# A change to a kernel

A Trainium2 kernel in raw Bass. Each change is traced through the code before it is run; then its result is given, and at the end why.

## The inputs

The reference program's inputs, by name, type and shape:

~~~text
L0_attn_x: float32 [4, 512, 128]
L0_attn_Wq: float32 [128, 128]
L0_attn_bq: float32 [128]
L0_attn_Wk: float32 [128, 128]
L0_attn_bk: float32 [128]
L0_attn_Wv: float32 [128, 256]
L0_attn_bv: float32 [256]
L0_attn_Wg: float32 [128, 256]
L0_attn_bg: float32 [256]
L0_attn_Wo: float32 [256, 128]
L0_attn_bo: float32 [128]
L0_ffn_wqkv: float32 [2, 128, 1536]
L0_ffn_q_scale: float32 [2, 64]
L0_ffn_k_scale: float32 [2, 64]
L0_ffn_wo: float32 [2, 512, 128]
L0_ffn_ln_g: float32 [2, 128]
L0_ffn_ln_b: float32 [2, 128]
L0_ffn_w1: float32 [2, 128, 682]
L0_ffn_b1: float32 [2, 682]
L0_ffn_w2: float32 [2, 341, 128]
L0_ffn_b2: float32 [2, 128]
L1_attn_Wk: float32 [128, 128]
L1_attn_Wq: float32 [128, 128]
L1_attn_Wv: float32 [128, 128]
L1_attn_Wo: float32 [128, 128]
L1_attn_bo: float32 [128]
L1_attn_kln_g: float32 [8]
L1_attn_kln_b: float32 [8]
L1_attn_qln_g: float32 [8]
L1_attn_qln_b: float32 [8]
L1_ffn_w1_w: float32 [512, 128]
L1_ffn_w1_s: float32 [512]
L1_ffn_w2_w: float32 [512, 128]
L1_ffn_w2_s: float32 [512]
L1_ffn_h1_w: float32 [512, 512]
L1_ffn_h1_s: float32 [512]
L1_ffn_h2_w: float32 [512, 512]
L1_ffn_h2_s: float32 [512]
L1_ffn_w3_w: float32 [128, 512]
L1_ffn_w3_s: float32 [128]
~~~

## The kernel

This version passes the check below. Parts that the changes do not touch are left out, as marked.

~~~python
from contextlib import ExitStack
import concourse.bass as bass
from concourse import mybir
ALU = mybir.AluOpType
ACT = mybir.ActivationFunctionType
F32 = mybir.dt.float32
F32R = mybir.dt.float32r
I32 = mybir.dt.int32
BF16 = mybir.dt.bfloat16
AX = mybir.AxisListType.X
P = 128
S = 512
NT = 4
G = 8
D = 128
# ... lines 16 to 22 left out
    at, out = 0, {}
# ... lines 24 to 34 left out
ROWS, ROWS_WIDTH = offsets(
    [("bvg1", 512), ("bo1", D), ("b2_0", D), ("b2_1", D), ("bo3", D), ("s3", D),
     ("g3", 256), ("b3", 256), ("qs0", 256), ("qs1", 256)])
CONSTS, CONSTS_WIDTH = offsets(
    [("ident", 128), ("rot1", 4 * S), ("headmask", 4), ("statemask", H1 * (V1 + 1)), ("chunkdecay", 1),
# ... lines 40 to 45 left out
def build(nc, x, wts, rows, consts, out):
    with ExitStack() as ctx:
        def sb(name, shape, dt=F32):
            return ctx.enter_context(nc.sbuf_tensor(name, shape, dt))
        def sem(name):
            return ctx.enter_context(nc.semaphore(name))
        W = sb("weights", [P, WEIGHTS_WIDTH])
        R = sb("rowconsts", [P, ROWS_WIDTH])
        C = sb("consts_sb", [P, CONSTS_WIDTH])
        xM = sb("x_tokens", [P, G, D])
        xi = sb("x_inner", [P, G, D])
        hT = sb("x_features", [P, 2, S + 1])
# ... lines 58 to 63 stand in the diff
        vareps = sb("vareps", [P, 4])
        rstd = sb("rstd", [P, 4])
        qS = sb("q_strips", [P, 2, S], F32R)
        qS2 = sb("q_strips_shifted", [P, 2, S], F32R)
        kS = sb("k_strips", [P, 3, S], F32R)
        later_bf = sb("later_bf", [P, P], BF16)
        gb3 = sb("gain_bias3", [P, 512])
        neg3 = sb("negmax3", [P, 16], F32R)
        ARENA = 23000
        STAGING = 22800
        arena = sb("arena", [P, ARENA])
# ... lines 75 to 84 left out
        def c_(name):
            a, n = CONSTS[name]
            return C[:, a:a + n]
        ident = c_("ident")
        VW = H1 * (V1 + 1)
        a1 = carve([("v", G * 512), ("scaled", 4 * S), ("qx", 4 * S), ("PT", 2 * 2048), ("qT", 2 * S), ("kT", 2 * S),
                    ("kM", 2 * S), ("state", 2 * 512), ("gap", 64), ("gate", G * 256), ("small2", 344),
                    ("statetmp", VW), ("on", 512), ("sq", 256), ("cg", 512), ("y", 512), ("yT", 512), ("oE", 1024),
                    ("z", 256), ("den", 16), ("ss", 16), ("gvar", 32), ("grstd", 32)])
# ... lines 94 to 106 left out
        z1 = a1["z"].rearrange("p (i d) -> p i d", i=2)
        gvar1 = a1["gvar"].rearrange("p (i d) -> p i d", i=2)
        grstd1 = a1["grstd"].rearrange("p (i d) -> p i d", i=2)
        qx1 = [a1[n].rearrange("p (c s) -> p c s", c=4) for n in ("qx", "scaled")]
        x_in = a1["PT"][:, 0:G * D].rearrange("p (g d) -> p g d", g=G)
        PT1 = a1["PT"].rearrange("p (i h d) -> p i h d", i=2, h=H1)
# ... lines 113 to 119 stand in the diff
        straight2 = a2["qk"][:, 2048:3072]
        swapped2 = a2["qk"][:, 3072:4096]
        gel2 = a2["qk"][:, 0:1024].rearrange("p (i d) -> p i d", i=2)
        hh2 = a2["qk"][:, 1024:4096].rearrange("p (b k s) -> p b k s", b=2, k=3)
        qT2 = a2["qT"].rearrange("p (i m d) -> p i m d", i=2, m=4)
        sm2 = a2["sm"].rearrange("p (i h j) -> p i h j", i=2, h=H2)
        PT2 = a2["PT"].rearrange("p (i h j) -> p i h j", i=2, h=H2)
        vA2 = a2["vA"].rearrange("p (i h d) -> p i h d", i=4, h=H2)
        vS2 = a2["vS"].rearrange("p (i h d) -> p i h d", i=4, h=H2)
        o2 = a2["o"].rearrange("p (i h d) -> p i h d", i=2, h=H2)
        oT2 = a2["oT"].rearrange("p (i m d) -> p i m d", i=2, m=4)
        hn2 = a2["hn"].rearrange("p (i d) -> p i d", i=2)
        ss2 = a2["ss"].rearrange("p (i d) -> p i d", i=2)
        rn2 = a2["rn"].rearrange("p (i d) -> p i d", i=2)
        a3 = carve([("QS", G * S), ("PT0", 4 * S), ("PT1", 4 * S), ("PT2", 2 * S), ("KS", G * S), ("vp", G * S),
                    ("oS", 512), ("oN", G * D), ("cen", 1024), ("sq", 512), ("z", 256), ("ss", 32), ("t", 128),
                    ("rs", 128), ("mx", 32), ("r", 16)])
# ... lines 137 to 145 left out
        rs3 = a3["rs"].rearrange("p (i d) -> p i d", i=NT)
        var3 = a3["z"][:, 0:128].rearrange("p (i d) -> p i d", i=NT)
        mx3 = a3["mx"].rearrange("p (i t h) -> p i t h", i=2, t=NT)
# ... lines 149 to 153 left out
        banks = ctx.enter_context(nc.psum_tensor("bank", [P, 8 * 512], F32))
# ... lines 155 to 167 left out
        EARLY, BETWEEN, RESULTS, ENDING = range(4)
        cleared = {when: [] for when in (EARLY, BETWEEN, RESULTS, ENDING)}
        def counter(name, when=EARLY):
            s = sem(name)
            cleared[when].append(s)
            return s
        stored = sem("stored")
        x_first = [counter(f"x_first{b}") for b in range(2)]
        xi_free = counter("xi_free")
        tables_ready = counter("tables_ready")
        dve_step = counter("dve_step", ENDING)
        pool_step = counter("pool_step")
        pe_xT, xT_ready = counter("pe_xT", BETWEEN), counter("xT_ready", BETWEEN)
        var_ready, rstd_ready = counter("var_ready", ENDING), counter("rstd_ready", ENDING)
        xM_ready = counter("xM_ready", BETWEEN)
        (pe_qk1, qk1_scaled, qkT_ready, pe_vg, gate_pre, gate_ready, pe_kM, kM_ready, ones_ready, pads1_ready,
         xb1_ready, qx_ready, pe_sc, PT1_ready, pe_o1, oE_ready, pe_back, pe_kv, state_ready, on_ready, gvar_ready,
         grstd_ready, cg_ready, y_ready, pe_yT, yT_ready, pe_wo1, z1_ready) = (counter(n) for n in (
# ... lines 186 to 189 left out
        (pads_ready, pe_hT, hT_ready, pe_q, pe_k, pe_v, sq_ready, ss_ready, rn_ready, qn_ready, swapped_ready,
         rot_ready, q_rotated, q_ready, pe_qT, pe_kT, qT_ready, kk_ready, vA_ready, pe_S, shift_ready, P_ready, pe_PT,
         PT2_ready, pe_O, o_ready, pe_oT, oT_ready, pe_wo2, xa_ready, pe_hs, hs_kept, hn_ready, pe_wg, pe_wa, gel_ready,
         hh_ready, xb2_ready, pe_w2, xf_ready) = (counter(n) for n in (
             "pads_ready", "pe_hT", "hT_ready", "pe_q", "pe_k", "pe_v", "sq_ready", "ss_ready", "rn_ready",
             "qn_ready", "swapped_ready", "rot_ready", "q_rotated", "q_ready", "pe_qT", "pe_kT", "qT_ready", "kk_ready", "vA_ready",
# ... lines 196 to 201 stand in the diff
         pe_B, E_ready, pe_V, oS_ready, pe_oS, oN_ready, pe_oN, oNT_ready, pe_wo3, z3_ready) = (counter(n) for n in (
             "strips_blank", "centred3", "pe_qkv3", "cen3_ready", "sq3_ready", "ss3_read", "v3_ready", "scaled3",
             "affine3", "affine_step", "strips_ready", "pe_qS", "pe_kS", "qS_ready", "kS_ready", "pe_A", "mx_ready",
             "negmax_ready", "pe_qS2", "qS2_ready", "pe_B", "E_ready", "pe_V", "oS_ready", "pe_oS", "oN_ready",
             "pe_oN", "oNT_ready", "pe_wo3", "z3_ready"))
        xb3_ready = counter("xb3_ready")
        hi_placed = counter("hi_placed")
        kept3 = counter("kept3")
        shifted3 = counter("shifted3")
        pe_f1, pe_f2, silu_ready, h0_ready = (counter(n, BETWEEN) for n in ("pe_f1", "pe_f2", "silu_ready", "h0_ready"))
        pe_h1, h1_ready, pe_h2, h2_ready = (counter(n, RESULTS) for n in ("pe_h1", "h1_ready", "pe_h2", "h2_ready"))
        pe_w3, w3s_ready, out_ready = (counter(n, ENDING) for n in ("pe_w3", "w3s_ready", "out_ready"))
# ... lines 214 to 216 left out
        def take(pe, key, until, bank=None):
# ... lines 218 to 279 left out
        LN1, LN2, LN3, LN4 = 0, 8, 32, 40
# ... lines 281 to 285 left out
        def tile(t):
            return slice(1 + t * P, 1 + (t + 1) * P)
        block = ctx.enter_context(nc.Block())
        @block.tensor
        def _(pe):
            def transposes(bank, sources, n=None):
                for i, src in enumerate(sources):
                    mm = pe.transpose(bank[:, i * P:(i + 1) * P], src, ident)
                return mm
            def features(c, b, ready, count, bank=None, src=xM):
                bank = take(pe, ("xT", c), [(xT_ready, c + 1)], bank=bank)
                pe.wait_ge(ready, count)
                transposes(bank, [src[:, 4 * b + t, :] for t in range(NT)]).then_inc(pe_xT, 1)
# ... lines 299 to 310 left out
            def retention():
# ... lines 312 to 329 left out
                def scores(g):
# ... lines 331 to 333 left out
                    for r in range(4):
                        bank = take(pe, ("sc", g, r), [(PT1_ready, 4 * g + r + 1)], bank=r)
                        rows = slice(32 * r, 32 * r + 32)
                        pe.matmul(bank[:].rearrange("p (c q) -> p c q", c=4), kT1[rows, b, t * P:(t + 1) * P],
                                  qx1[b][rows, :, t * P:(t + 1) * P], start=True, stop=True).then_inc(pe_sc, 1)
                def outputs(g):
# ... lines 340 to 344 left out
                    if t:
                        pe.wait_ge(state_ready, 3 * b + t)
                        for r in range(4):
                            pe.matmul(bank[:, r * P:(r + 1) * P], state[:, b, 4 * r:4 * r + 4, :],
                                      qT1[:, b, t * P:(t + 1) * P], start=(r == 0), stop=False, skip_group_check=True)
                    for r in range(4):
                        pe.wait_ge(PT1_ready, 4 * g + r + 1)
                        for c in range(4):
                            mm = pe.matmul(bank[32 * c:32 * c + 32, r * P:(r + 1) * P], v1[:, g, 4 * r + c, :],
                                           PT1[:, g % 2, 4 * r + c, :], start=(t == 0 and r == 0), stop=(r == 3),
                                           skip_group_check=True)
# ... lines 356 to 366 left out
                for b in range(2):
                    features(b, b, x_first[b], 16, bank=BANK1["xT"][b], src=x_in)
# ... lines 369 to 372 left out
                scores(0)
                values_gates(1)
                key_tokens(1)
                for s in range(1, G + 1):
                    if s < G:
                        scores(s)
# ... lines 379 to 384 left out
            def window_layer(l):
                src = xM if l == 0 else xi
                def window_features(b):
# ... lines 388 to 393 left out
                    transposes(bank, [src[:, 4 * b + j, :] for j in range(NT)]).then_inc(pe_hT, 1)
                for s in range(G + 5):
# ... lines 396 to 415 left out
                    if 0 <= g < G:
# ... lines 417 to 419 left out
                        mm = pe.matmul(bank[:, 0:64], c_("shift"), xi[:, g, 64:P], start=True, stop=(g % NT == 0))
                        if g % NT:
                            mm = pe.matmul(bank[:, 0:64], c_("carry"), xi[:, g - 1, 64:P], start=False, stop=True)
# ... lines 423 to 456 left out
                    if 0 <= g < G:
                        n = G * l + g
                        pe.wait_ge(qT_ready, n + 1)
                        pe.wait_ge(kk_ready, n + 1)
                        first = 0 if g % NT == 0 else 1
                        if n == 0:
                            pe.wait_ge(tables_ready, 1)
# ... lines 464 to 472 stand in the diff
                                for w in range(2):
                                    mm = pe.matmul(bank[64 * w:64 * w + 64, m * P:(m + 1) * P],
                                                   qT2[rows, g % 2, m, 64 * w:64 * w + 64],
                                                   kk2[rows, g % 2, m, 64 * w:64 * w + P],
                                                   start=False, stop=True, skip_group_check=True)
# ... lines 478 to 530 left out
            def normed(l, g):
# ... lines 532 to 536 left out
                pe.wait_ge(hn_ready, n + 1)
                mm = pe.transpose(held(("hT", i))[:, t * P:(t + 1) * P], hn2[:, g % 2, :], ident)
                mm.then_inc(pe_hT, 1)
            def causal():
# ... lines 541 to 550 left out
                def strip_sources(src, u):
                    b, quad = divmod(u, 4)
                    return [src[:, 4 * b + t, 4 * quad:4 * quad + 4, :].rearrange("p h r -> p (h r)")
# ... lines 554 to 573 left out
                def masked(bank, col):
                    return pe.matmul(bank[:, col:col + P], ident_bf[:], later_bf[:],
                                     start=False, stop=True, skip_group_check=True)
                def first_pass(fills):
                    for f in fills:
# ... lines 579 to 583 left out
                        for n in range(2):
                            rows = slice(64 * p + 32 * n, 64 * p + 32 * n + 32)
                            for t, at in A_GROUPS[group]:
                                pe.matmul(psum[2 * i + n][:, at:at + (t + 1) * P], qS[rows, u % 2, t * P:(t + 1) * P],
                                          kS[rows, u % 3, 0:(t + 1) * P], start=(at == 0), stop=False,
                                          skip_group_check=True)
# ... lines 590 to 595 left out
                def second_pass(fills):
                    for f in fills:
# ... lines 598 to 601 left out
                        for n in range(2):
                            rows = slice(64 * p + 32 * n, 64 * p + 32 * n + 32)
# ... lines 604 to 730 left out
        def _(dve):
            steps = [0]
            def link(ins):
                steps[0] += 1
                ins.then_inc(dve_step, 1)
# ... lines 736 to 742 left out
            def norm_apply(k, dst, src):
                dve.wait_ge(rstd_ready, k + 1)
                return dve.tensor_scalar(dst, src, meanvar[:, k % 4, 0:1], rstd[:, k % 4:k % 4 + 1],
                                         ALU.subtract, ALU.mult)
# ... lines 747 to 754 left out
            def residual(g):
# ... lines 756 to 759 left out
                dve.tensor_tensor(z1[:, g % 2, :], held(("wo1", g))[:, 0:P], xi[:, g, :], ALU.add)\
# ... lines 761 to 763 left out
            def retention_normed(g):
                norm_apply(LN1 + g, xM[:, g, :], z1[:, g % 2, :]).then_inc(xM_ready, 1)
            def retention():
# ... lines 767 to 769 left out
                def projected(b):
                    for kind in range(4):
# ... lines 772 to 775 left out
                        dve.scalar_tensor_tensor(out=scaled1[:, kind, :], in0=held(("qk1", i))[:],
                                                 scalar=w_("bqk1")[:, kind:kind + 1],
                                                 in1=c_("rot1")[:, kind * S:(kind + 1) * S],
                                                 op0=ALU.add, op1=ALU.mult).then_inc(qk1_scaled, 1)
                def values_gates(b):
                    for t in range(NT):
                        g = 4 * b + t
                        dve.wait_ge(pe_vg, g + 1)
                        dve.tensor_tensor(v1[:, g, :, 0:V1],
                                          held(("vg", g))[:, 0:256].rearrange("p (h d) -> p h d", h=H1),
                                          r_("bvg1")[:, 0:256].rearrange("p (h d) -> p h d", h=H1), ALU.add)
                        dve.tensor_tensor(gate1[:, g, :], held(("vg", g))[:, 256:512], r_("bvg1")[:, 256:512],
                                          ALU.add).then_inc(gate_pre, 1)
                def masked(g):
# ... lines 790 to 793 left out
                    for c in range(4):
                        dve.wait_ge(pe_sc, 4 * g + c + 1)
                        dve.tensor_tensor(PT1[:, g % 2, 4 * c:4 * c + 4, :],
                                          held(("sc", g, c))[:].rearrange("p (h j) -> p h j", h=4),
                                          c_("causal1").unsqueeze(1).to_broadcast([P, 4, P]), ALU.mult)\
                            .then_inc(PT1_ready, 1)
                def update_state(g):
# ... lines 801 to 805 left out
                    mask = c_("statemask").rearrange("p (h d) -> p h d", h=H1)
                    if t == 0:
                        dve.tensor_tensor(kept, fresh, mask, ALU.mult).then_inc(state_ready, 1)
                    else:
                        link(dve.tensor_tensor(tmp, fresh, mask, ALU.mult))
                        dve.wait_ge(pe_o1, g)
                        dve.scalar_tensor_tensor(out=kept, in0=kept, scalar=c_("chunkdecay"),
                                                 in1=tmp, op0=ALU.mult, op1=ALU.add).then_inc(state_ready, 1)
                def normalise(g):
# ... lines 815 to 819 left out
                    total, minus = o[:, :, V1:V1 + 1], a1["ss"].unsqueeze(2)
                    link(dve.tensor_scalar(minus, total, -1.0, None, ALU.mult))
# ... lines 822 to 825 left out
                    dve.tensor_tensor(on1[:, g % 2], o[:, :, 0:V1], den.to_broadcast([P, H1, V1]), ALU.mult)\
                        .then_inc(on_ready, 1)
                    dve.wait_ge(on_ready, g + 1)
                    link(dve.tensor_tensor(sq1[:], on1[:, g % 2], on1[:, g % 2], ALU.mult))
                    link(dve.tensor_reduce(a1["ss"], sq1[:], AX, ALU.add))
                    if g >= 2:
                        dve.wait_ge(grstd_ready, g - 1)
                    dve.tensor_scalar(gvar1[:, g % 2, :], a1["ss"], 1.0 / V1, EPS, ALU.mult, ALU.add)\
# ... lines 834 to 851 left out
            def gated_hidden(l, b, kb):
# ... lines 853 to 855 left out
                dve.scalar_tensor_tensor(out=hh2[0:K, b, kb, :], in0=held(("wa", i))[0:K, :],
                                         scalar=w_(f"b1_{l}")[0:K, kb:kb + 1], in1=gel2[0:K, i % 2, :],
                                         op0=ALU.add, op1=ALU.mult).then_inc(hh_ready, 1)
            def window_layer(l):
                src = xM if l == 0 else xi
# ... lines 861 to 864 left out
                first = LN2 + G * l
                def shifted_stats(g):
                    n = G * l + g
                    dve.wait_ge(pe_hs, n + 1)
                    if n >= 2:
                        dve.wait_ge(pe_hT, hn_seen(n - 2))
                    dve.tensor_copy(hn2[:, g % 2, 64:P], held(("hs", n))[:, 0:64]).then_inc(hs_kept, 1)
# ... lines 872 to 883 stand in the diff
                    if g < G:
                        n = G * l + g
                        t = g % NT
                        if n < 3:
                            residual(G - 3 + n)
                        if n < 4:
# ... lines 890 to 893 left out
                        link(dve.tensor_reduce(ss2[:, g % 2, :], sq2.rearrange("p (h d) -> p h d", d=D2),
                                               AX, ALU.add))
# ... lines 896 to 900 left out
                        for i, name in enumerate("qk"):
# ... lines 902 to 904 left out
                            dve.tensor_tensor(plain, raw, table2[:, l, 0, t, i:i + 1, :].to_broadcast([P, H2, D2]),
                                              ALU.mult)
                            dve.tensor_tensor(swap[:, :, 0:32], raw[:, :, 32:64],
                                              table2[:, l, 1, t, i:i + 1, 0:32].to_broadcast([P, H2, 32]), ALU.mult)
                            dve.tensor_tensor(swap[:, :, 32:64], raw[:, :, 0:32],
                                              table2[:, l, 1, t, i:i + 1, 32:64].to_broadcast([P, H2, 32]),
                                              ALU.mult).then_inc(swapped_ready, 1)
                        if n == 0:
                            gated(G - 1)
                        if g in FIRST_TILES:
                            dve.wait_ge(swapped_ready, 2 * n + 2)
                            dve.tensor_tensor(straight2, straight2, swapped2, ALU.add).then_inc(rot_ready, 1)
# ... lines 917 to 920 left out
                            for half, done in ((1, qn_ready), (0, q_ready)):
                                at = slice(512 * half, 512 * half + 512)
                                ins = dve.tensor_tensor(qk2[:, g % 2, at].rearrange("p (h d) -> p h d", d=D2),
                                                        straight2[:, at].rearrange("p (h d) -> p h d", d=D2),
                                                        rn2[:, g % 2, H2 * half:H2 * half + H2].unsqueeze(2)
                                                        .to_broadcast([P, H2, D2]), ALU.mult)
                                ins.then_inc(done, 1)
                            dve.sem_inc(q_rotated)
                    g = s - 1
                    if 0 <= g < G:
# ... lines 931 to 933 left out
                        for c in range(2):
                            dve.wait_ge(pe_S, 2 * n + c + 1)
                            scores = held(("S", n, c))[:].rearrange("p (h j) -> p h j", h=4)
                            dve.tensor_reduce(a2["nb"][:, 4 * c:4 * c + 4], scores, AX, ALU.max, negate=True)\
                                .then_inc(shift_ready, 1)
                    g = s - 3
                    if 0 <= g < G:
                        n = G * l + g
                        dve.wait_ge(pe_wo2, n + 1)
                        dve.tensor_tensor(xi[:, g, :], held(("wo2", n))[:, 0:P], src[:, g, :], ALU.add)\
                            .then_inc(xa_ready, 1)
                    g = s - 2
                    if 0 <= g < G:
# ... lines 947 to 949 left out
                        for c in range(2):
                            dve.wait_ge(pe_O, 2 * n + c + 1)
                            o = held(("O", n, c))[:, 0:260].rearrange("p (h d) -> p h d", h=4)
                            rs = a2["rs"][:, 4 * c:4 * c + 4].unsqueeze(2)
                            link(dve.reciprocal(rs, o[:, :, D2:D2 + 1]))
                            dve.tensor_tensor(o2[:, g % 2, 4 * c:4 * c + 4, :], o[:, :, 0:D2],
                                              rs.to_broadcast([P, 4, D2]), ALU.mult).then_inc(o_ready, 1)
# ... lines 957 to 965 left out
            def fed_normed(g):
                norm_apply(LN2 + 2 * G + g, xM[:, g, :], xi[:, g, :]).then_inc(xM_ready, 1)
            def fed_forward(l, b):
                dve.wait_ge(xb2_ready, 2 * l + b + 1)
                for t in range(NT):
# ... lines 971 to 978 left out
                    dve.tensor_tensor(xi[:, g, :], fed, xi[:, g, :], ALU.add).then_inc(xf_ready, 1)
                    if l == 1:
                        dve.wait_ge(xf_ready, n + 1)
                        norm_stats(LN2 + 2 * G + g, [xi[:, g, :]])
                        if t:
                            fed_normed(g - 1)
            def centre_weights():
                qk = w_("qkv3")[:, 0:256].rearrange("p (h d) -> p h d", h=32)
                mean = a2["rn"].unsqueeze(2)
                link(dve.tensor_reduce(a2["rn"], qk, AX, ALU.add))
                link(dve.tensor_scalar(mean, mean, 1.0 / D3, None, ALU.mult))
                dve.tensor_tensor(qk, qk, mean.to_broadcast([P, 32, D3]), ALU.subtract).then_inc(centred3, 1)
            def causal():
                def stats3(g):
                    dve.wait_ge(sq3_ready, g + 1)
                    ss = a3["ss"]
                    dve.tensor_reduce(ss, sq3[:, g % 2], AX, ALU.add).then_inc(ss3_read, 1)
                    dve.wait_ge(ss3_read, g + 1)
                    link(dve.tensor_scalar(var3[:, g % NT, :], ss, 1.0 / D3, EPS, ALU.mult, ALU.add))
                def roots():
                    v, y = a3["z"][:, 0:128], a3["rs"]
                    half, t = a3["z"][:, 128:256], a3["t"]
# ... lines 1001 to 1008 left out
                def scale(g):
                    dve.wait_ge(cen3_ready, g + 1)
                    n, flat = cen3[:, g % NT], cen3[:, g % NT].rearrange("p h d -> p (h d)")
                    ins = dve.tensor_tensor(n, n, rs3[:, g % NT, :].unsqueeze(2).to_broadcast([P, 32, D3]), ALU.mult)
                    if g < 2:
                        link(ins)
                        link(dve.tensor_tensor(flat, flat, gb3[:, 0:256], ALU.mult))
                        dve.tensor_tensor(flat, flat, gb3[:, 256:512], ALU.add).then_inc(affine3, 1)
                    else:
                        ins.then_inc(scaled3, 1)
# ... lines 1019 to 1026 left out
                def maxima(f):
                    u, group, p = fill_of(f)
                    dve.wait_ge(pe_A, f + 1)
                    scores = pair_view(place["A", f])
                    for t, at in A_GROUPS[group]:
                        ins = dve.tensor_reduce(mx3[:, u % 2, t, 2 * p:2 * p + 2], scores[:, :, at:at + (t + 1) * P],
                                                AX, ALU.max)
                    ins.then_inc(mx_ready, 1)
                def negated(u):
                    b, quad = divmod(u, 4)
                    dve.wait_ge(mx_ready, NF * (u + 1))
                    mx = mx3[:, u % 2]
# ... lines 1039 to 1044 left out
                    dve.scalar_tensor_tensor(out=dst[:, :, :, 25], in0=mx, scalar=-1.0, in1=neg,
                                             op0=ALU.mult, op1=ALU.subtract).then_inc(negmax_ready, 1)
# ... lines 1047 to 1054 left out
                def finish(g):
# ... lines 1056 to 1063 left out
                    if g % NT:
                        norm_apply(LN3 + g - 1, xM[:, g - 1, :], z3[:, (g - 1) % 2, :]).then_inc(xM_ready, 1)
# ... lines 1066 to 1074 left out
                for s in range(END):
# ... lines 1076 to 1083 left out
                    for g in SCALE_AT.get(s, ()):
                        scale(g)
# ... lines 1086 to 1089 left out
                    if s == NORMED3_AT:
                        norm_apply(LN3 + NT - 1, xM[:, NT - 1, :], z3[:, (NT - 1) % 2, :]).then_inc(xM_ready, 1)
# ... lines 1092 to 1098 left out
                norm_apply(LN3 + G - 1, xM[:, G - 1, :], z3[:, (G - 1) % 2, :]).then_inc(xM_ready, 1)
            def hidden(i):
# ... lines 1101 to 1103 left out
                dve.scalar_tensor_tensor(out=h04[:, b, k, :], in0=held(("f2", i))[:],
                                         scalar=w_("s4")[:, 4 + k:5 + k], in1=silu4[:, i % 2, :],
                                         op0=ALU.mult, op1=ALU.mult).then_inc(h0_ready, 1)
            def mlp():
                for i in range(4, 8):
                    hidden(i)
                def normed(g):
                    norm_apply(LN4 + g, xi[:, g, :], held(("w3", g))[:, 0:P]).then_inc(out_ready, 1)
# ... lines 1112 to 1118 left out
            def centre_values():
# ... lines 1120 to 1122 left out
                for v, mean in ((w_("vg1")[:, 0:256], a1["den"]), (r_("bvg1")[:, 0:256], a1["ss"])):
                    heads = v.rearrange("p (h d) -> p h d", h=H1)
                    dve.tensor_reduce(mean, heads, AX, ALU.add).then_inc(centred1, 1)
                    dve.wait_ge(centred1, done + 1)
                    dve.tensor_scalar(mean, mean, 1.0 / V1, None, ALU.mult).then_inc(centred1, 1)
                    dve.wait_ge(centred1, done + 2)
                    dve.tensor_tensor(heads, heads, mean.unsqueeze(2).to_broadcast([P, H1, V1]), ALU.subtract)\
# ... lines 1130 to 1146 left out
        def _(act):
            def evac(dst, src):
                return act.activation(dst, src, ACT.Copy)
# ... lines 1150 to 1157 left out
            def retention():
# ... lines 1159 to 1166 left out
                def expand(b):
                    act.wait_ge(qkT_ready, 4 if b else 1)
                    act.wait_ge(consts_loaded[1], 16)
                    for c in range(4):
                        ins = act.activation(qx1[b][:, c, :], qT1[:, b, :], ACT.Copy, scale=c_("headmask")[:, c:c + 1])
                    ins.then_inc(qx_ready, 1)
# ... lines 1173 to 1185 left out
                    if g >= 2:
                        act.wait_ge(pe_back, g - 1)
                    evac(oE1[:, g % 2, :], held(("oT1", g))[:]).then_inc(oE_ready, 1)
            def window_layer(l):
                def window_features(b):
                    i = 4 * l + b
# ... lines 1192 to 1198 stand in the diff
                    if g < G:
                        n = G * l + g
                        if g == 0:
                            window_features(0)
                        if n:
                            act.wait_ge(ss_ready, n)
# ... lines 1205 to 1218 left out
                    if 0 <= g < G:
                        n = G * l + g
                        act.wait_ge(pe_kT, n + 1)
                        src = held(("kT", n))[:].rearrange("p (m d) -> p m d", m=4)
                        if n:
                            act.wait_ge(pe_S, 2 * n)
                        ins = evac(kk2[:, g % 2, :, 64:192], src)
                        if g % NT < NT - 1:
                            ins = evac(kk2[:, (g + 1) % 2, :, 0:64], src[:, :, 64:P])
                        ins.then_inc(kk_ready, 1)
# ... lines 1229 to 1240 left out
                    if 0 <= g < G:
                        n = G * l + g
                        if n >= 2:
                            act.wait_ge(pe_O, 2 * (n - 1))
                        for c in range(2):
# ... lines 1246 to 1251 stand in the diff
                        if n >= 2:
                            act.wait_ge(pe_PT, 2 * (n - 1))
                        for c in range(2):
                            act.wait_ge(shift_ready, 2 * n + c + 1)
                            for m in range(4):
                                h = 2 * m + c
# ... lines 1258 to 1264 stand in the diff
                act.wait_ge(pe_hT, (2 + G) * l + 2 + NT * (b + 1))
                act.activation(hT[:, b, 1:S + 1], held(("hT", i))[:], ACT.Identity,
                               bias=w_(f"ln2_{l}")[:, 1:2], scale=w_(f"ln2_{l}")[:, 0:1]).then_inc(hT_ready, 1)
            def gelu(l, b, kb):
                i, K = 3 * (2 * l + b) + kb, KB[kb]
                act.wait_ge(pe_wg, i + 1)
                if i >= 2:
                    act.wait_ge(hh_ready, i - 1)
# ... lines 1273 to 1279 stand in the diff
            def causal():
                def projected(g):
                    act.wait_ge(pe_qkv3, g + 1)
                    bank = held(("qkv3", g))
                    if g >= NT:
# ... lines 1285 to 1367 left out
            def hidden(i):
# ... lines 1369 to 1371 left out
                act.activation(silu4[:, i % 2, :], held(("f1", i))[:], ACT.Silu,
                               scale=w_("s4")[:, i % 4:i % 4 + 1]).then_inc(silu_ready, 1)
            def mlp():
                def wide(name, dst, done, ready, at, b, ks):
                    for k in ks:
                        i = 4 * b + k
                        act.wait_ge(done, i + 1)
                        act.activation(dst[:, b, k, :], held((name, i))[:], ACT.Gelu,
                                       scale=w_("s4")[:, at + k:at + k + 1]).then_inc(ready, 1)
# ... lines 1381 to 1402 left out
        def _(pool):
            def root(k):
                pool.wait_ge(var_ready, k + 1)
                pool.tensor_tensor(rstd[:, k % 4:k % 4 + 1], vareps[:, k % 4:k % 4 + 1], neghalf[:], ALU.pow)\
                    .then_inc(rstd_ready, 1)
            def tables():
                pool.wait_ge(consts_loaded[2], 16)
                pool.wait_ge(rows_loaded[1], 16)
# ... lines 1411 to 1416 stand in the diff
                for l in range(2):
                    gains = r_(f"qs{l}").rearrange("p (k d) -> p k d", k=4)
                    for k in range(4):
                        ins = pool.tensor_tensor(table2[:, l, k % 2, :, k // 2, :], rot2[:, k, :, :],
                                                gains[:, k:k + 1, :].to_broadcast([P, NT, D2]), ALU.mult)
                ins.then_inc(tables_ready, 1)
            def retention():
# ... lines 1424 to 1428 left out
                for b in range(2):
                    if b:
                        pool.wait_ge(xi_free, 1)
                        pool.tensor_tensor(xi[:], x_in, r_("bo1").unsqueeze(1).to_broadcast([P, G, D]), ALU.add)\
                            .then_inc(xb1_ready, 1)
                    for side, dst in ((0, qT1), (1, kT1)):
                        pool.wait_ge(qk1_scaled, 4 * b + 2 * side + 2)
                        pool.tensor_tensor(dst[:, b, :], scaled1[:, 2 * side, :], scaled1[:, 2 * side + 1, :],
                                           ALU.add).then_inc(qkT_ready, 1)
                tables()
                for s in range(G):
# ... lines 1440 to 1442 left out
                    if g < G:
# ... lines 1444 to 1447 left out
                        pool.tensor_tensor(cg1[:, g % 2], on1[:, g % 2],
                                           gate1[:, g, :].rearrange("p (h d) -> p h d", h=H1), ALU.mult)\
                            .then_inc(cg_ready, 1)
                        pool.wait_ge(gvar_ready, g + 1)
                        pool.tensor_tensor(grstd1[:, g % 2, :], gvar1[:, g % 2, :],
                                           neghalf[:].to_broadcast([P, H1]), ALU.pow).then_inc(grstd_ready, 1)
# ... lines 1454 to 1463 left out
            def window_layer(l):
                for s in range(G + 4):
                    if l == 0 and s < 3:
                        root(LN1 + G - 3 + s)
                    if s >= 4:
                        root(LN2 + G * l + s - 4)
# ... lines 1470 to 1476 left out
                    if g < G:
                        n = G * l + g
                        pool.wait_ge(ss_ready, n + 1)
                        pool.tensor_tensor(rn2[:, g % 2, :], ss2[:, g % 2, :], neghalf[:].to_broadcast([P, 16]),
                                           ALU.pow).then_inc(rn_ready, 1)
                        if g not in FIRST_TILES:
                            pool.wait_ge(rn_ready, n + 1)
                            for half, rotated, done, seen in ((1, rot_ready, qn_ready, pe_kT),
                                                              (0, q_rotated, q_ready, pe_qT)):
                                at = slice(512 * half, 512 * half + 512)
                                pool.wait_ge(swapped_ready, 2 * n + 1 + half)
                                pool.tensor_tensor(straight2[:, at], straight2[:, at], swapped2[:, at], ALU.add)\
# ... lines 1489 to 1492 left out
                                pool.tensor_tensor(qk2[:, g % 2, at].rearrange("p (h d) -> p h d", d=D2),
                                                   straight2[:, at].rearrange("p (h d) -> p h d", d=D2),
                                                   rn2[:, g % 2, H2 * half:H2 * half + H2].unsqueeze(2)
                                                   .to_broadcast([P, H2, D2]), ALU.mult).then_inc(done, 1)
            def half_biased(l, b):
                half = slice(NT * b, NT * b + NT)
                pool.wait_ge(rows_loaded[1], 16)
                pool.wait_ge(pe_hs, G * l + NT * (b + 1))
                pool.wait_ge(hn_ready, G * l + NT * (b + 1))
                ins = pool.tensor_tensor(xi[:, half, :], xi[:, half, :],
                                         r_(f"b2_{l}").unsqueeze(1).to_broadcast([P, NT, D]), ALU.add)
                if l == 0:
                    ins.then_inc(xb2_ready, 1)
                else:
                    ins.then_inc(pool_step, 1)
                    pool.wait_ge(pool_step, b + 1)
                    pool.tensor_tensor(xi[:, half, :], xi[:, half, :], xM[:, half, :], ALU.add).then_inc(xb2_ready, 1)
# ... lines 1510 to 1519 left out
            def gelu_layer(l):
                if l == 1:
                    for g in range(NT):
                        root(LN2 + 2 * G + g)
                half_biased(l, 1)
            def causal():
                def affine(g):
                    pool.wait_ge(scaled3, g - 1)
                    flat = cen3[:, g % NT].rearrange("p h d -> p (h d)")
                    pool.tensor_tensor(flat, flat, gb3[:, 0:256], ALU.mult).then_inc(affine_step, 1)
                    pool.wait_ge(affine_step, g - 1)
                    pool.tensor_tensor(flat, flat, gb3[:, 256:512], ALU.add).then_inc(shifted3, 1)
                def keep(f):
                    u, group, p = fill_of(f)
                    pool.wait_ge(E_ready, f + 1)
                    for t, at in B_GROUPS[group]:
                        diagonal = PT3[group][:, 2 * p:2 * p + 2, at:at + P]
                        ins = pool.affine_select(out=diagonal, in_=diagonal, pattern=[[0, 2], [1, P]],
                                                 compare_op=ALU.is_ge, fill=0.0, base=0, channel_multiplier=-1)
                    ins.then_inc(kept3, 1)
# ... lines 1540 to 1560 left out
            with pool.Fori(0, 2) as it:
# ... lines 1562 to 1568 left out
                pool.tensor_tensor(w3s, w_("w3").rearrange("p (c d) -> p c d", c=4),
                                   r_("s3").unsqueeze(1).to_broadcast([P, 4, D]), ALU.mult).then_inc(w3s_ready, 1)
# ... lines 1571 to 1574 left out
        def _(sp):
# ... lines 1576 to 1593 left out
            with sp.Fori(0, 2) as it:
# ... lines 1595 to 1610 left out
                sp.wait_ge(rstd_ready, LN3 + G)
# ... lines 1612 to 1637 left out
def _layout(inp):
# ... lines 1639 to 1647 left out
    def cols(*vs):
# ... lines 1649 to 1677 left out
    rows = np.ascontiguousarray(np.concatenate([r[n] for n in ROWS])[None, :])
# ... lines 1679 to 1700 left out
    half = np.arange(0, D2, 2, dtype=f32)
# ... lines 1702 to 1705 left out
    scale = base[None, :].astype(np.float64) ** ((pos - S // 2) / float(WIN // 2))[:, None]
    scale = np.concatenate([scale, scale], 1)
# ... lines 1708 to 1729 left out
~~~

## The check

Each version is built for the chip and then run in the instruction-level simulator with its race detector on. The run must end, and the outputs must be finite and agree with the reference within bounds. A version can fail by a data race, a semaphore race, a deadlock, NaN or inf, wrong values, a read of memory that it has not written, or a refusal by the build. The simulator fills memory that was never written with NaN and refuses most reads of bytes that still belong to an earlier tile. The race detector takes semaphore waits and drains, with what follows from them, as order. Queue order serves between TensorE's matmuls and transposes, except in the row-tile case below; on another engine it does not order a compute instruction's write after an earlier compute instruction's read, whatever the distance. It also counts as data races, when nothing orders them, two engines on one PSUM bank and 32-partition quadrant, reads included; two matmuls from different row tiles of one tiling mode into one bank and quadrant; and two Pool instructions in which different Q7 cores both read or both write the same 16 partitions, the cores being counted from each operand's start partition. A wait on an engine's compute instruction covers its earlier compute instructions. Most reads of SBUF or PSUM bytes last written under another tensor's name are refused, padding included.

## Change 1, to the kernel above

~~~diff
--- before.py
+++ after.py
@@ -58,6 +58,7 @@
         table2 = sb("rotary2", [P, 2, 2, NT, 2, D2])
         band_bf = sb("band_bf", [P, 2, P], BF16)
         ident_bf = sb("ident_bf", [P, P], BF16)
+        twin_bf = sb("twin_bf", [P, P], BF16)
         neghalf = sb("neghalf", [P, 1])
         stats = sb("bn", [P, 12])
         meanvar = sb("meanvar", [P, 4, 2])
@@ -113,7 +114,7 @@
         VA = H2 * (D2 + 1)
         a2 = carve([("kk", 2 * 4 * 192), ("sq", 1024), ("qT", 2 * S), ("gap", 512), ("qk", 4096), ("sm", 2 * 1024),
                     ("PT", 2 * 1024), ("vA", 4 * VA), ("vS", 4 * VA), ("o", 1024), ("oT", 1024), ("hn", 256),
-                    ("ss", 32), ("rn", 32), ("mx", 8), ("rs", 8), ("nb", 8)])
+                    ("ss", 32), ("rn", 32), ("mx", 8), ("rs", 8), ("nb", 8), ("nm", 2)])
         kk2 = a2["kk"].rearrange("p (i m j) -> p i m j", i=2, m=4)
         sq2 = a2["sq"]
         qk2 = a2["qk"][:, 0:2048].rearrange("p (i d) -> p i d", i=2)
@@ -196,6 +197,7 @@
              "pe_S", "shift_ready", "P_ready", "pe_PT", "PT2_ready", "pe_O", "o_ready", "pe_oT",
              "oT_ready", "pe_wo2", "xa_ready", "pe_hs", "hs_kept", "hn_ready", "pe_wg", "pe_wa", "gel_ready", "hh_ready",
              "xb2_ready", "pe_w2", "xf_ready"))
+        nm_ready = counter("nm_ready")
         vS_landed = [counter(f"vS_landed{i}") for i in range(4)]
         (strips_blank, centred3, pe_qkv3, cen3_ready, sq3_ready, ss3_read, v3_ready, scaled3, affine3, affine_step,
          strips_ready, pe_qS, pe_kS, qS_ready, kS_ready, pe_A, mx_ready, negmax_ready, pe_qS2, qS2_ready,
@@ -464,9 +466,14 @@
                             pe.wait_ge(pads_ready, 1)
                         for c in range(2):
                             bank = take(pe, ("S", n, c), [(P_ready, 2 * n + c + 1)], bank=BANK2["S"][c])
-                            pe.matmul(bank[:].rearrange("p (h j) -> p h j", h=4), ident_bf[:],
-                                      band_bf[:, first:first + 1, :].to_broadcast([P, 4, P]),
-                                      start=True, stop=False, skip_group_check=True)
+                            scores = bank[:].rearrange("p (h j) -> p h j", h=4)
+                            if first == 0:
+                                pe.matmul(scores, ident_bf[:], band_bf[:, 0:1, :].to_broadcast([P, 4, P]),
+                                          start=True, stop=False, skip_group_check=True)
+                            else:
+                                rows = slice(64 * c, 64 * c + 64)
+                                pe.matmul(scores, twin_bf[rows, :], band_bf[rows, 1:2, :].to_broadcast([64, 4, P]),
+                                          start=True, stop=False, skip_group_check=True)
                         for m in range(4):
                             for half in range(2):
                                 rows, bank = slice(64 * half, 64 * half + 64), held(("S", n, half))
@@ -872,12 +879,14 @@
                     dve.wait_ge(hs_kept, n + 1)
                     dve.wait_ge(xa_ready, n + 1)
                     norm_stats(first + g, [xi[:, g, 0:64], hn2[:, g % 2, 64:P]])
-                def shifted_normed(g):
-                    norm_apply(first + g, hn2[:, g % 2, 0:64], xi[:, g, 0:64])
-                    norm_apply(first + g, hn2[:, g % 2, 64:P], hn2[:, g % 2, 64:P]).then_inc(hn_ready, 1)
+                def shifted_mean(g):
+                    k = first + g
+                    dve.wait_ge(rstd_ready, k + 1)
+                    dve.tensor_scalar(a2["nm"][:, g % 2:g % 2 + 1], meanvar[:, k % 4, 0:1], rstd[:, k % 4:k % 4 + 1], -1.0,
+                                      ALU.mult, ALU.mult).then_inc(nm_ready, 1)
                 for s in range(G + 5):
                     if s >= 5:
-                        shifted_normed(s - 5)
+                        shifted_mean(s - 5)
                     if 4 <= s < G + 4:
                         shifted_stats(s - 4)
                     g = s
@@ -1192,7 +1201,14 @@
                     act.wait_ge(pe_hT, (2 + G) * l + b + 1)
                     evac(hT[0:64, b, 0:S], held(("hT", i))[0:64, :])
                     evac(hT[64:P, b, 1:S + 1], held(("hT", i))[64:P, :]).then_inc(hT_ready, 1)
-                for s in range(G + 3):
+                def shifted_normed(g):
+                    n, k = G * l + g, LN2 + G * l + g
+                    act.wait_ge(nm_ready, n + 1)
+                    for half, src in ((slice(0, 64), xi[:, g, 0:64]), (slice(64, P), hn2[:, g % 2, 64:P])):
+                        ins = act.activation(hn2[:, g % 2, half], src, ACT.Identity, bias=a2["nm"][:, g % 2:g % 2 + 1],
+                                             scale=rstd[:, k % 4:k % 4 + 1])
+                    ins.then_inc(hn_ready, 1)
+                for s in range(G + 5):
                     if s == G + 1:
                         normed_features(l, 0)
                     g = s
@@ -1246,6 +1262,8 @@
                             act.wait_ge(pe_PT, 2 * n + c + 1)
                             evac(PT2[:, g % 2, 4 * c:4 * c + 4, :].rearrange("p h j -> p (h j)"),
                                  held(("PT", n, c))[:]).then_inc(PT2_ready, 1)
+                    if s >= 5:
+                        shifted_normed(s - 5)
                     g = s - 1
                     if 0 <= g < G:
                         n = G * l + g
@@ -1258,7 +1276,7 @@
                                 ins = act.activation(sm2[:, g % 2, h, :], held(("S", n, c))[:, m * P:(m + 1) * P],
                                                      ACT.Exp, bias=a2["nb"][:, 4 * c + m:4 * c + m + 1], scale=1.0)
                             ins.then_inc(P_ready, 1)
-                    if s > G:
+                    if G < s < G + 4:
                         gelu(l, 0, s - G - 1)
             def normed_features(l, b):
                 i = 4 * l + 2 + b
@@ -1273,7 +1291,6 @@
                 act.activation(gel2[0:K, i % 2, :], held(("wg", i))[0:K, :], ACT.Gelu,
                                bias=w_(f"b1_{l}")[0:K, 3 + kb:4 + kb], scale=1.0).then_inc(gel_ready, 1)
             def gelu_layer(l):
-                gelu(l, 0, 2)
                 normed_features(l, 1)
                 for kb in range(3):
                     gelu(l, 1, kb)
@@ -1411,6 +1428,8 @@
                 for dst, name in ((band_bf[:, 0, :], "band_first"), (band_bf[:, 1, :], "band"),
                                   (ident_bf[:], "ident")):
                     pool.tensor_copy(dst, c_(name))
+                for cols in (slice(0, 64), slice(64, P)):
+                    pool.tensor_tensor(twin_bf[:, cols], c_("ident")[:, 0:64], c_("ident")[:, 64:P], ALU.add)
                 first, last = ROWS["g3"][0], ROWS["b3"][0] + 256
                 pool.tensor_scalar(gb3[:], R[:, first:last], float(D) ** -0.25, None, ALU.mult)
                 rot2 = c_("rot2").rearrange("p (k t d) -> p k t d", k=4, t=NT)
~~~

### Trace

1. Hunks in order.
- `twin_bf`: new SBUF tensor, [128,128] BF16, 256 bytes per partition.
- `carve` for a2 gains `("nm", 2)` at its end.
- New semaphore `nm_ready`, an EARLY counter.
- PE window scores: for `first == 1` the mask matmul takes 64 rows of `twin_bf` and `band_bf`, by bank c.
- DVE: `shifted_normed` becomes `shifted_mean`, writing `nm` and incrementing `nm_ready`.
- ACT: new `shifted_normed` writing `hn2` and incrementing `hn_ready`; the loop grows to G+5.
- ACT: the call sits after the PT2 evacuation; `gelu` runs at s = 9, 10, 11; the call `gelu(l, 0, 2)` leaves `gelu_layer`.
- Pool `tables()`: two `tensor_tensor` instructions fill `twin_bf`.

2. Contents of `twin_bf`. Each half is `c_("ident")[:, 0:64]` plus `c_("ident")[:, 64:P]`, so twin[p, q] is 1 exactly where p mod 64 = q mod 64. Inputs and output start at partition 0, so the Q7 cores keep their own partitions. The two writes use disjoint columns. The identity is already read in this function by the copy to `ident_bf`. Both writes precede the last table instruction, `ins.then_inc(tables_ready, 1)`, and PE does `pe.wait_ge(tables_ready, 1)` at n == 0, before any use. An add of zeros and ones into BF16 is exact and is no accumulation.

3. Value of the new mask. With rows 64c..64c+63, output row q receives `band` row 64c + q mod 64. Is that the old row q? The score matmul for query half w reads keys `64 * w:64 * w + P`, so key column j lies at the same distance from query q mod 64 in both halves. A band set by relative position therefore repeats every 64 rows. The layout line for "band" is left out, but the printed geometry requires this. Tiles 0 and 4 take `band_first` through the old path.

4. Row tiles. Bank c now gets its mask from rows 64c, and the following score matmuls use `rows = slice(64 * half, 64 * half + 64)` into `held(("S", n, half))`. Bank 0 thus gets only row tile 0 and bank 1 only row tile 64, for g = 1, 2, 3, 5, 6, 7. Both operands start at the same partition. The mask has `start=True` over 128 output partitions and 512 columns, one bank, and the score matmuls have `start=False`. By the Trainium skill's PSUM page the first clears the bits of all quadrants written and sets them for its columns, so the scores add. The bank is reused after `P_ready`. No row-tile clash is present.

5. Where does `nm` fall in the arena? With H2 = 8 and D2 = 64 the a2 entries before it sum to 1536+1024+1024+512+4096+2048+2048+2080+2080+1024+1024+256+32+32+8+8+8 = 18840. The a1 entries through `small2` sum to 4096+2048+2048+4096+1024+1024+1024+1024+64+2048+344 = 18840. So the reserved `small2` covered a2's old tail exactly, and `nm` lies on the first two words of a1's `statetmp`. This is a suspicion: is `statetmp` still live at the first write of `nm`?

6. `tmp` is written and read only in `update_state` on DVE. Its last read carries `.then_inc(state_ready, 1)`. PE waits `state_ready` at 3b + t, which is 6 for g = 7, before that tile's outputs. DVE's later normalising of g = 7 consumes those outputs through the `pe_o1`, `oE_ready`, `pe_back` chain. `nm` is first written in window layer 0 at s = 5, after the residuals of tiles 5 to 7. The earlier read is therefore ordered by waits. In a3 the words fall in `oN` (17920 to 18944), which already covers `hn` and is written after attention that depends on `hn_ready`. The overlap closes.

7. Data for the ACT instructions. `nm = mean * rstd * -1`, a legal [P,1] `tensor_scalar` with one pointer and one immediate. ACT then gives rstd * x + nm, which equals (x - mean) * rstd. Scale and bias are [128,1] SBUF pointers. DVE waited `rstd_ready`, and ACT waits `nm_ready` at n + 1, so Pool's `rstd`, DVE's `xi` and the DVE copy into `hn2[:, g % 2, 64:P]` are all ordered before the reads. The second activation overwrites its own input in place, element by element.

8. Reuse of two-slot buffers. For n = 2, `nm` and `hn2` slot 0 held n = 0. `shifted_stats(2)` waits `pe_hT` at `hn_seen(0)`, and PE's transpose waited `hn_ready` at 1. That follows both ACT instructions, since the increment is on the last. `shifted_mean(2)` comes later on DVE, and ACT follows it. The same holds for n = 15 against n = 13.

9. Reuse of `rstd`, four slots, now read by ACT. Pool's `root(k + 4)` waits on statistics that passed `hn_seen(g + 2)`, so the ACT read of g is finished inside the layers, n = 8 against n = 4 included. After layer 1, `root(24)` to `root(27)` replace k = 20 to 23. The statistics of g = 7 waited for g = 5, and `pe_w2` for half 0 needs the `gelu` at s = 11, which ACT issues after g = 6. For k = 23, g = 7 at s = 12, safety needs PE's `normed(1, 7)` ahead of `w2` for half 0. Those PE lines are left out.

10. Later writes of `xi`. `half_biased` waits `hn_ready` at 4 or 8 plus 8l before its add, so it now waits for ACT's reads. `fed_forward` waits `xb2_ready`. Neither write can overtake an ACT read.

11. Progress. At s = 5 ACT evacuates PT for tile 3, then waits for `nm` of tile 0, then does the exponentials of tile 4. DVE forms that `nm` at the top of s = 5 from Pool's root of s = 4; neither needs the later part of ACT's s = 5. `normed_features(l, 0)` at s = 9 needs tiles 0 to 3, normalised by ACT at s = 5 to 8. At s = 11 `gelu` kb = 2 needs `pe_wg` and the first `hh_ready`; tile 7 is normalised only after it, at s = 12. A cycle could arise, for example, if PE put `normed(s - 5)` ahead of PT(s - 2), or `normed(7)` ahead of the first half's `wg` or `wa`. The positions on PE, and of `gated_hidden` on DVE, are left out, so no cycle is shown.

12. The loop's end. At s = 11 and 12 the visible tile bodies are guarded by `g < G` or `0 <= g < G`. `gelu` runs exactly three times per first half, as before. `hn_ready` is incremented eight times per layer. `nm_ready` joins the EARLY clear list through `counter`.

13. Weighing. No printed line shows a wrong value, an unordered access or a wait cycle. The riskiest new access is `nm` over `statetmp`, closed by the `state_ready` wait on PE and the DVE waits that follow from it. The remaining risk is the unseen PE order of `normed`, as a deadlock or as a race on `rstd`. The forecast is a pass.

Verdict before the run: it passes the check (chance of passing: 71 in 100).

### Result

The version passed the check. It also gave the right result on a Trainium2 chip.

## Why change 1 passed

A near version failed with a data race:

~~~text
RaceCondition: Serialization hazard (Pool instruction with Q7 core 4 reading SBUF partitions 64-79 then Pool instruction with Q7 core 0 reading SBUF partitions 64-79): the earlier instruction is Pool instruction #16 and engine Pool is only synchronized with Pool instructions through #10 when the current instruction issues; two Q7 cores both reading, or both writing, the same 16 SBUF partitions at the same time can corrupt data and hang the Pool engine (seen on trn2 hardware). Make the Pool engine wait for the earlier instruction's completion before it issues the current one.
Earlier instruction:
[cut]
~~~

From that version to this one:

~~~diff
--- before.py
+++ after.py
@@ -1429,7 +1429,6 @@
                                   (ident_bf[:], "ident")):
                     pool.tensor_copy(dst, c_(name))
-                for rows in (slice(0, 64), slice(64, P)):
-                    for cols in (slice(0, 64), slice(64, P)):
-                        pool.tensor_copy(twin_bf[rows, cols], c_("ident")[rows, rows])
+                for cols in (slice(0, 64), slice(64, P)):
+                    pool.tensor_tensor(twin_bf[:, cols], c_("ident")[:, 0:64], c_("ident")[:, 64:P], ALU.add)
                 first, last = ROWS["g3"][0], ROWS["b3"][0] + 256
                 pool.tensor_scalar(gb3[:], R[:, first:last], float(D) ** -0.25, None, ALU.mult)
~~~

The fragile place is the filling of `twin_bf` on Pool. The passing line is `pool.tensor_tensor(twin_bf[:, cols], c_("ident")[:, 0:64], c_("ident")[:, 64:P], ALU.add)`. Both inputs and the output span all partitions from 0, so core k works on partitions 16k to 16k+15, as in the neighbouring `pool.tensor_copy(dst, c_(name))`. Only columns are sliced.

The near version copied 64-row blocks, `pool.tensor_copy(twin_bf[rows, cols], c_("ident")[rows, rows])`. With `rows = slice(64, P)` the operand starts at partition 64, so core 0 reads partitions 64-79. An earlier instruction starting at 0 reads them with core 4. The message reports exactly this pair of cores, with no wait on the earlier instruction. The part printed here gives #16 without its source line, which is cut; likely #16 is one of the full-height copies just above, since the copies with rows 0 to 63 have no core 4.

The rule, from the message, is that two Q7 cores must not both read, or both write, the same 16 partitions at the same time. Disjoint columns do not help.

Both forms give the same matrix: a one where p mod 64 equals q mod 64. PE reads it only after `pe.wait_ge(tables_ready, 1)`, whose increment is on a later Pool instruction.

The trace in hindsight. The forecast was right. Step 2 decided it: "Inputs and output start at partition 0, so the Q7 cores keep their own partitions." Step 13 named `nm` over `statetmp` as riskiest instead; the recount agrees, 18840 words before each. 

Step 3 rested on the left-out band layout, step 9 on the left-out PE place of `normed(1, 7)`, and step 11 on left-out PE and DVE positions and on the left-out tile index of the PT evacuation. The simulator pass settles, for this program, the mask values, the absence of a reported race on `rstd` and the absence of a deadlock. The chip run separately gave the right result; it does not show those orders.

To carry over. When a change adds Pool compute instructions on a slice of partitions, check each operand's start partition against the neighbouring Pool instructions: unless a wait or an explicit drain separates them, a start at 64 beside full-height instructions can put two Q7 cores on the same 16 partitions, both reading or both writing, even when the columns are disjoint.
